# A change to a kernel

A Trainium2 kernel in raw Bass. Each change is traced through the code before it is run; then its result is given, and at the end why.

## The inputs

From the reference program:

~~~python
kernel_name = 'mk_gnn_ffn_d1_gnn_r32_29fac0'
~~~

The reference program's inputs, by name, type and shape:

~~~text
x: float32 [3125, 256]
src: int32 [50000]
dst: int32 [50000]
edge_weight: float32 [50000]
L0_gnn_W: float32 [256, 256]
L0_gnn_b: float32 [256]
L0_ffn_sW1: float32 [256, 256]
L0_ffn_sb1: float32 [256]
L0_ffn_sW2: float32 [256, 128]
L0_ffn_sb2: float32 [128]
L0_ffn_sW3: float32 [128, 256]
L0_ffn_sb3: float32 [256]
L0_ffn_eW1: float32 [4, 256, 128]
L0_ffn_eb1: float32 [4, 128]
L0_ffn_eW2: float32 [4, 128, 64]
L0_ffn_eb2: float32 [4, 64]
L0_ffn_eW3: float32 [4, 64, 256]
L0_ffn_eb3: float32 [4, 256]
L0_ffn_gW: float32 [256, 4]
L0_ffn_gb: float32 [4]
~~~

## The kernel

This version passes the check below. Parts that the changes do not touch are left out, as marked.

~~~python
from collections import namedtuple
from contextlib import ExitStack
import concourse.bass as bass
from concourse import mybir
P = 128
F32 = mybir.dt.float32
I32 = mybir.dt.int32
ALU = mybir.AluOpType
ACT = mybir.ActivationFunctionType
AX_X = mybir.AxisListType.X
LN_EPS = 1e-5
N_NODES, N_EDGES, D = 3125, 50000, 256
KD = D // P
N_TILES = -(-N_NODES // P)
TAIL = N_NODES - (N_TILES - 1) * P
PAIR = 2 * P
# ... lines 17 to 19 left out
COLS = 392
# ... lines 21 to 29 left out
BATCH = 12
QUADS = 3
N_BATCHES = -(-G_CHUNKS // BATCH)
BASES = 4 * N_BATCHES
BELOW = MARGIN
REACH = STEP * (BATCH - 1) + 2 * MARGIN + STEP
RAW_BATCHES = 2
RING = 3
KEEP = 6
ROW_SLOTS = RING * BATCH
WIN = 5
HI = N_TILES
GROUP = 4
BLOCK = 16
STEPS_A, STEPS_B, LOOK = 7, 8, 12
THRESH = STEPS_A * STEPS_B
# ... lines 46 to 52 stand in the diff
REC0 = [sum(LOADED[:v]) for v in range(len(DENSE))]
N_WINDOWS = sum(LOADED)
LAST_PAD = N_NODES - 1 + WIN
CHECK0 = G_NODES // STEP - 5
N_CHECK = N_CHUNKS - CHECK0
assert N_EDGES == N_NODES * P // STEP and max(WINDOWS) < THRESH
def chunk_at(b, pos):
    order = [TRIPLE * g + i for i in range(TRIPLE) for g in range(4)]
    order = [j for j in order if b * BATCH + j < G_CHUNKS]
    return order[pos]
def batch_size(b):
    return min(BATCH, G_CHUNKS - b * BATCH)
def quad(b, i):
    return [(pos, chunk_at(b, pos)) for pos in range(batch_size(b)) if chunk_at(b, pos) % TRIPLE == i]
def batches_of(u):
    lo, hi = u.tile * P, u.tile * P + u.tok
    step = STEP * BATCH
# ... lines 70 to 75 stand in the diff
def block_of(v, g):
    return [(w, t0 // BLOCK) for w, t0, _ in BLOCKS].index((v, g * GROUP // BLOCK))
# ... lines 78 to 88 stand in the diff
        pieces += [("mult", v, h) for h in range(HI)]
    names = ("lin", "turn", "l1a", "l1b", "l1c", "l2", "tgt", "spr", "l3")
    waiting = {"G": list(GATHERED), "D": list(DENSE)}
    open_units, merged = [], []
    def put(engine, at, *item):
        orders[engine].append((at, len(orders[engine]), item))
    def after(item, plus=0.0):
        return done[item] + plus if item in done else 1e9
    def batch_ready(b):
        t = gather[b]
        if b > 0:
            t = max(t, after(("batch", b - 1), 0.9))
# ... lines 101 to 103 left out
    def data_ready(u):
        if u.kind == "G":
            return after(("batch", batches_of(u)[-1]), 0.9)
# ... lines 107 to 110 left out
    def step_ready(name, u):
        q = units.index(u)
        before = units[q - 1] if q else None
        def free(step, plus):
            return after((step, before), plus) if before else 0.0
        return {"lin": lambda: max(after(("merge", u), 0.9) if u.kind == "G" else 0.0, free("lin", 0.8)),
                "turn": lambda: max(after(("lin", u), 3.6), free("tgt", 0.6)),
                "l1a": lambda: max(after(("turn", u), 0.8), free("l2", 1.3)),
                "l1b": lambda: 0.0,
                "l1c": lambda: after(("l1a", u), 1.0),
                "l2": lambda: after(("l1c", u), 1.0),
                "tgt": lambda: after(("l1a", u), 5.0),
                "spr": lambda: max(after(("tgt", u), 0.6), free("l3", 0.8)),
                "l3": lambda: max(after(("spr", u), 1.0), after(("l2", u), 1.9))}[name]()
    def piece_ready(item):
# ... lines 126 to 132 stand in the diff
        if h:
            return 0.0
        t = after(("build", max(k for k, (w, g) in enumerate(GROUPS) if w == v)), 1.0)
        return max(t, after(("lin", DENSE[v - 1]))) if v else t
    def cost(item):
        name = item[0]
        if name in ("batch", "build"):
            return 1.65 if name == "batch" else 1.13
        u = DENSE[item[1]] if name == "mult" else item[1]
        half = u.tok / PAIR
# ... lines 143 to 145 left out
    while batches or pieces or open_units or waiting["G"] or waiting["D"]:
        ready = []
        if batches:
            ready.append((batch_ready(*batches[0]), 0, ("batch",) + batches[0]))
        for rank, (u, left) in enumerate(open_units):
            ready.append((step_ready(left[0], u), 2 + rank, (left[0], u)))
        if len(open_units) < 2:
            for u in [waiting[kind][0] for kind in "DG" if waiting[kind]]:
                ready.append((start_ready(u), 1, ("merge" if u.kind == "G" else "lin", u)))
        if pieces:
            ready.append((piece_ready(pieces[0]), 9, pieces[0]))
        now = max(now, min(r[0] for r in ready))
        _, _, item = min((r for r in ready if r[0] <= now), key=lambda r: (r[1], r[0]))
        name, of = item[0], item[1]
        if name == "batch":
            batches.pop(0)
        elif name in ("build", "mult"):
            pieces.pop(0)
        elif of not in units:
            units.append(of)
            waiting[of.kind].pop(0)
            open_units.append((of, list(names if name == "merge" else names[1:])))
        else:
            left = next(l for u, l in open_units if u == of)
            left.pop(0)
            open_units = [(u, l) for u, l in open_units if l]
        begin, now = now, now + cost(item)
        done[item] = now
        put("pe", begin, *item)
        if name == "batch":
            b = of
            put("dve", max(after(("batch", b - RING), 0.05) if b >= RING else 0.0, begin - 6.0),
                "select", b)
            put("dve", max([begin - 5.0] + ([done[("merge", u)] + 0.05 for u in users_of(b - KEEP)]
                                            if b >= KEEP else [])), "place", b)
            put("act", now + 0.1, "windows", b)
        elif name == "build":
            v, g = GROUPS[of]
            if g * GROUP % BLOCK == 0:
                put("dve", max(0.0, begin - 5.5), "records", block_of(v, g))
# ... lines 186 to 191 stand in the diff
        elif name == "merge":
            put("act", now + 0.1, "sums", of)
        elif name == "lin":
            put("dve", begin - 2.0, "bias", of)
            put("dve", now + 0.1, "residual", of)
            put("act", now + 1.7, "std", of)
            put("dve", now + 2.2, "norm", of)
        elif name == "turn":
            put("act", now + 0.1, "xt", of)
        elif name == "l1a":
            put("dve", begin + 0.5, "route", of)
            put("act", begin + 1.2, "ex", of)
            put("dve", begin + 2.6, "rank", of)
            put("act", now + 0.1, "h1a", of)
            put("act", max(now + 0.2, begin + 3.6), "gex", of)
            put("dve", max(now + 0.3, begin + 4.6), "mix", of)
        elif name == "l1b":
            put("act", max(now + 0.1, done[("l1a", of)] + 0.9), "h1b", of)
        elif name == "l1c":
            put("act", max(now + 0.1, done[("l1a", of)] + 1.5), "h1", of)
        elif name == "l2":
            put("act", now + 0.1, "h2", of)
        elif name == "tgt":
            put("dve", now + 0.1, "turned", of)
        elif name == "spr":
            put("dve", max(now + 0.1, done[("l2", of)] + 1.0), "weigh", of)
        elif name == "l3":
            put("dve", now + 0.1, "finish", of)
    return {e: [item for _, _, item in sorted(o, key=lambda r: r[:2])] for e, o in orders.items()}, units
ORDER, UNITS = schedule()
class WorkingSet:
    pass
def build(nc, x, src, src_tail, dst, dst_tail, nxt, nxt_tail, wgt, wgt_tail, rec, gnn_wt, gnn_b, sw1,
          ew1, b1, sw2, ew2, b2, sw3, ew3, b3, gate_w, gate_b, out, force_general=False):
    table = nc.dram_tensor("normalised_rows", [N_NODES, D], F32)
    assert len(UNITS) == len(GATHERED) + len(DENSE)
    assert any(unit.tok == PAIR for unit in UNITS[:UNITS.index(DENSE[-1])])
    with ExitStack() as ctx:
        def sb(name, shape, dt=F32):
            return ctx.enter_context(nc.sbuf_tensor(name, shape, dt))
        def bank(name):
# ... lines 233 to 235 left out
        x_sb = sb("x_sb", [P, N_TILES, D])
        xn_all = sb("xn_all", [P, N_TILES, D])
# ... lines 238 to 248 left out
        src_first = sb("src_first", [P, RAW_BATCHES * BATCH], I32)
        src_all = sb("src_all", [P, COLS], I32)
        dst_i = sb("dst_i", [P, COLS], I32)
# ... lines 252 to 254 left out
        w_all = sb("w_all", [P, COLS])
        starts = sb("starts", [P, COLS])
        rel = sb("rel", [P, BASES, TRIPLE])
        posn = sb("posn", [P, N_BATCHES])
        batch_at = sb("batch_at", [P, N_BATCHES])
        in_window = sb("in_window", [P, 1])
        slots = sb("slots", [P, SLOT])
        faults = sb("faults", [P, 8])
        fault = sb("fault", [P, 1])
        worst = sb("worst", [1, 1])
# ... lines 265 to 270 stand in the diff
        rows = sb("rows", [P, ROW_SLOTS, D])
        select = sb("select", [P, RING, BATCH, SLOT])
        windows = sb("windows", [P, KEEP, D])
        place = sb("place", [P, KEEP, REACH])
        records = sb("records", [P, N_WINDOWS + GROUP, 3], I32)
        hi_i = sb("hi_i", [P, N_WINDOWS], I32)
        lo_i = sb("lo_i", [P, N_WINDOWS], I32)
        hi_f = sb("hi_f", [P, N_WINDOWS])
        lo_f = sb("lo_f", [P, N_WINDOWS])
        wn_f = sb("wn_f", [P, N_WINDOWS])
        low_1h = sb("low_1h", [P, RING, GROUP, P])
        high_1h = sb("high_1h", [P, RING, GROUP, HI])
        node_1h = sb("node_1h", [P, RING, GROUP, WIN])
        high_node = sb("high_node", [P, RING, GROUP, HI, WIN])
        dense = sb("dense", [P, HI, max(WINDOWS) * WIN])
# ... lines 286 to 292 stand in the diff
        top_row = sb("top_row", [P, P])
        ones = sb("ones", [P, P])
        before = sb("before", [P, E, E])
        owner = sb("owner", [P, 2, P])
        gnn_wt_sb = sb("gnn_wt_sb", [P, KD, D])
        gnn_b_sb = sb("gnn_b_sb", [P, D])
        sw1_sb = sb("sw1_sb", [P, KD, D])
        ew1_sb = sb("ew1_sb", [P, KD, E, P])
# ... lines 301 to 304 left out
        sw3_sb = sb("sw3_sb", [P, D])
        ew3_sb = sb("ew3_sb", [P, 2, D])
        b3_sb = sb("b3_sb", [P, D])
        gate_w_sb = sb("gate_w_sb", [P, KD, E])
        gate_b_sb = sb("gate_b_sb", [P, E])
        sums = [sb(f"sums{k}", [P, KD, PAIR]) for k in range(2)]
        u = WorkingSet()
        u.x1 = [sb(f"x1_{k}", [P, 2, D]) for k in range(2)]
# ... lines 313 to 316 left out
        u.xn = sb("xn", [P, 2, D])
        u.xt = sb("xt", [P, KD, PAIR])
# ... lines 319 to 335 left out
        u.mix_t = sb("mix_t", [P, PAIR])
        u.h1 = sb("h1", [P, H1, PAIR])
        u.h2 = sb("h2", [P, 3, PAIR])
        u.y = sb("y", [P, 2, D])
# ... lines 340 to 345 left out
        window_ps = bank("window_ps")
# ... lines 347 to 351 left out
        u.hid_ps = [bank(f"hid{k}_ps") for k in range(2)]
# ... lines 353 to 356 left out
        groups = [(4 * g, 4) for g in range(6)] + [(N_TILES - 1, 1)]
        s_x = [sem(f"s_x{g}") for g in range(len(groups))]
# ... lines 359 to 376 left out
        s_normed_v = sem("s_normed_v")
# ... lines 378 to 383 left out
        s_row_normed_v = sem("s_row_normed_v")
# ... lines 385 to 391 left out
        s_smaller_n = sem("s_smaller_n")
        s_counted = sem("s_counted")
        s_begin = sem("s_begin")
# ... lines 395 to 400 left out
        s_table = sem("s_table")
# ... lines 402 to 406 left out
        s_windows = sem("s_windows")
        s_merged = sem("s_merged")
        s_records = [sem(f"s_records{i}") for i in range(len(BLOCKS))]
# ... lines 410 to 423 left out
            "ahead tied tied_before glow gex order rank kept ktotal kinv mix mix_turned mixt "
            "h1a h1b h1 l2 h2 spread mixed end y").split()
        s = {n: sem("ffn_" + n) for n in steps_of_unit}
        s_l1 = [sem(f"s_l1_{k}") for k in range(3)]
        s_held = {n: sem(f"s_held_{n}") for n in ("pool", "pe", "dve")}
        s_gen_rows = [sem(f"s_gen_rows{j}") for j in range(GEN)]
        s_gen_idx = sem("s_gen_idx")
        s_gen_rel = sem("s_gen_rel")
# ... lines 432 to 439 stand in the diff
            return [min(unit.tok - t * P, P) for t in range(unit.T)]
        def stores_of(unit):
            return 1 if unit.tok % P == 0 else 2
        def stores_before(n):
            return sum(stores_of(unit) for unit in UNITS[:n])
        def gathered_before(n):
            return sum(unit.kind == "G" for unit in UNITS[:n])
        def rows_wait(b, i):
            return 16 * sum(len(quad(c, i)) for c in range(b % RING, b + 1, RING))
        @block.sync
        def _(sp):
            sp.dma_start(src_first[:, :], src[:, 0:RAW_BATCHES * BATCH]).then_inc(s_first_src, 16)
            sp.dma_start(dst_i[:, CHECK0:N_CHUNKS - 1], dst[:, CHECK0:N_CHUNKS - 1]).then_inc(s_dense_edges, 16)
            for g, (t0, n) in enumerate(groups):
                if n == 4:
                    sp.dma_start(x_sb[:, t0:t0 + n, :],
                                 x[t0 * P:(t0 + n) * P, :].rearrange("(t p) d -> p t d", p=P)
                                 ).then_inc(s_x[g], 16)
                    if g == 3:
                        sp.dma_start(dst_i[:, 0:CHECK0], dst[:, 0:CHECK0]).then_inc(s_edges, 16)
                else:
                    sp.wait_ge(s_pad, 1)
                    sp.dma_start(x_sb[0:TAIL, t0, :], x[t0 * P:N_NODES, :]).then_inc(s_x[g], 16)
            sp.dma_start(nxt_i[:, 0:N_CHECK - 1], nxt[:, CHECK0:N_CHUNKS - 1]).then_inc(s_nxt, 16)
            sp.dma_start(src_all[:, 0:N_CHUNKS - 1], src).then_inc(s_src, 16)
            sp.dma_start(w_all[:, 0:N_CHUNKS - 1], wgt).then_inc(s_wgt, 16)
            def load(dst_ap, src_ap):
                sp.dma_start(dst_ap, src_ap).then_inc(s_w, 16)
            def load_records(i):
                v, t0, n = BLOCKS[i]
                if t0 == 0:
                    sp.wait_ge(s_begin_i, v + 1)
                with sp.Fori(0, n, GROUP) as t:
                    _, begins = nc.values_load_multi_w_load_instructions(
                        begin_i[0:1, v, bass.ds(t + t0, GROUP)], engines=[sp.engine], min_val=0,
                        max_val=N_EDGES - P, skip_runtime_bounds_check_because=
                        "VectorE takes the minimum with the last begin, and counts are not negative")
                    for k, at in enumerate(begins):
                        sp.dma_start(records[:, bass.ds(t + (REC0[v] + t0 + k), 1), :].rearrange(
                            "p t c -> p (t c)"), rec[bass.ds(at, P), :]).then_inc(s_records[i], 16)
            def load_weights():
                sp.wait_ge(s_pad, 2)
                load(gnn_b_sb[:, :], gnn_b.to_broadcast([P, D]))
# ... lines 483 to 494 left out
            def store(n):
                unit = UNITS[n]
                sp.wait_ge(s["y"], n + 1)
                whole, at = unit.tok // P, unit.tile * P
                sp.dma_start(out[at:at + whole * P, :].rearrange("(t p) d -> p t d", p=P),
                             u.y[:, 0:whole, :]).then_inc(s_out, 16)
                if whole < unit.T:
# ... lines 502 to 510 stand in the diff
                    stored += 1
            for n in range(stored, len(UNITS)):
                store(n)
            sp.wait_ge(s_out, 16 * stores_before(len(UNITS)))
            for i in range(len(BLOCKS)):
                sp.wait_ge(s_records[i], 16 * BLOCKS[i][2])
        @block.gpsimd
        def _(pool):
            pool.iota(starts[:, :], pattern=[[STEP, COLS]], base=-MARGIN, channel_multiplier=0,
# ... lines 520 to 538 left out
            for b in range(RAW_BATCHES):
                for i in range(QUADS):
                    for pos, j in quad(b, i):
                        c = b * BATCH + j
                        pool.indirect_dma_start(
                            rows[:, b * BATCH + pos, :], None, x[:, :],
# ... lines 545 to 547 left out
            pool.wait_ge(s_table, 16 * len(groups))
            pool.wait_ge(s_flag, 1)
            with pool.If(pool.value_load(flag[0:1, 0:1], min_val=0, max_val=1)):
                for b in range(RAW_BATCHES, N_BATCHES):
                    for i in range(QUADS):
                        slot = b % RING * QUADS + i
                        if b >= RING:
                            pool.wait_ge(s_used[slot], b // RING)
                        for pos, j in quad(b, i):
                            c = b * BATCH + j
                            pool.indirect_dma_start(
                                rows[:, b % RING * BATCH + pos, :], None, table[:, :],
                                bass.IndirectOffsetOnAxis(ap=src_all[:, c:c + 1], axis=0)
# ... lines 561 to 567 stand in the diff
                    for j in range(GEN):
                        pool.indirect_dma_start(
                            rows[:, j, :], None, table[:, :],
                            bass.IndirectOffsetOnAxis(ap=src_now[:, j:j + 1], axis=0)
                        ).then_inc(s_gen_rows[j], 16)
        @block.scalar
        def _(act):
            last_chunk = slice(N_CHUNKS - 1, N_CHUNKS)
            act.wait_ge(s_pad, 1)
            act.dma_start(dst_i[0:TAIL_EDGES, last_chunk], dst_tail).then_inc(s_dense_edges, 16)
            act.dma_start(nxt_i[0:TAIL_EDGES, N_CHECK - 1:N_CHECK], nxt_tail).then_inc(s_nxt, 16)
            act.dma_start(w_all[0:TAIL_EDGES, last_chunk], wgt_tail).then_inc(s_wgt, 16)
            act.dma_start(src_all[0:TAIL_EDGES, last_chunk], src_tail).then_inc(s_src, 16)
# ... lines 581 to 587 stand in the diff
                else:
                    act.dma_start(table[t0 * P:N_NODES, :], xn_all[0:TAIL, t0, :]).then_inc(s_table, 16)
            def normalise_rows(b):
                c = slice(b * BATCH, (b + 1) * BATCH)
                act.wait_ge(s_row_var, b + 1)
# ... lines 593 to 599 stand in the diff
            for g, (t0, n) in enumerate(groups):
                r = P if n == 4 else TAIL
                act.wait_ge(s_var0, g + 1)
                act.activation(std0[0:r, t0:t0 + n], mv0[0:r, t0:t0 + n, 1], ACT.Sqrt,
                               bias=eps[0:r, :]).then_inc(s_std0, 1)
                if g:
                    store_table(g - 1)
                act.wait_ge(s_shift0, g + 1)
                for t in range(t0, t0 + ACT_TILES[g]):
# ... lines 609 to 611 left out
            store_table(len(groups) - 1)
            for b in range(RAW_BATCHES):
                normalise_rows(b)
            def copy_windows(b):
                full = P if batch_size(b) == BATCH else SLOT * len(quad(b, 0))
# ... lines 617 to 619 left out
                act.activation(windows[0:full, b % KEEP, :], window_ps[0:full, 0:D],
                               ACT.Copy).then_inc(s_windows, 1)
# ... lines 622 to 632 left out
            def copy_sums(n):
                unit = UNITS[n]
                if unit.kind == "G":
# ... lines 636 to 664 left out
            def relu1(q, k):
# ... lines 666 to 669 left out
                for m in (2 * k, 2 * k + 1):
                    last = act.activation(u.h1[:, m, 0:tok],
                                          by_half(u.hid_ps[k % 2])[:, m % 2, 0:tok],
                                          ACT.Relu, bias=b1_sb[:, m:m + 1])
                last.then_inc(s[("h1a", "h1b", "h1")[k]], 1)
            def relu2(q):
# ... lines 676 to 679 left out
                act.activation(u.h2[:, 0, 0:tok], u.hid_ps[1][:, 0:tok], ACT.Relu,
                               bias=b2_sb[:, 0:1])
                for k in range(2):
                    last = act.activation(u.h2[:, 1 + k, 0:tok],
                                          by_half(u.hid_ps[0])[:, k, 0:tok],
# ... lines 685 to 687 left out
            with act.If(act.value_load(flag[0:1, 0:1], min_val=0, max_val=1)):
                for name, what in ORDER["act"]:
                    q = UNITS.index(what) if what in UNITS else what
# ... lines 691 to 706 left out
                    else:
                        relu1(q, ("h1a", "h1b", "h1").index(name))
# ... lines 709 to 711 left out
                    copy_turned(q)
                    gates_exp(q)
                    relu1(q, 0)
                    weights_exp(q)
                    relu1(q, 1)
                    relu1(q, 2)
                    relu2(q)
        @block.tensor
# ... lines 720 to 726 stand in the diff
            pe.wait_ge(s_edge, 1)
            pe.matmul(u.tok_ps[:, 0:BASES], top_row[:, :],
                      dst_f[:, 0:BASES * TRIPLE:TRIPLE], start=True, stop=True)
            for g in range(4):
                last = pe.matmul(u.mid_ps[SLOT * g:SLOT * (g + 1), 0:N_BATCHES], top_row[:, 0:SLOT],
                                 dst_f[:, TRIPLE * g:BASES * TRIPLE:BATCH], start=True, stop=True)
            last.then_inc(s_base, 1)
# ... lines 734 to 741 stand in the diff
                if b:
# ... lines 743 to 749 stand in the diff
                    for pos, j in quad(b, i):
                        g = j // TRIPLE
                        final = b * BATCH + j + 1 == G_CHUNKS or i == TRIPLE - 1
                        last = pe.matmul(window_ps[SLOT * g:SLOT * (g + 1), 0:D],
                                         select[:, b % RING, j, :],
                                         rows[:, b % RING * BATCH + pos, :], start=(i == 0), stop=final)
                    last.then_inc(s_used[b % RING * QUADS + i], 1)
            def merge(n):
                unit = UNITS[n]
                mine = batches_of(unit)
                pe.wait_ge(s_windows, mine[-1] + 1)
# ... lines 761 to 764 left out
                for b in mine:
                    full = P if batch_size(b) == BATCH else SLOT * len(quad(b, 0))
                    at = STEP * BATCH * b - BELOW
                    lo, hi = max(lo_node, at), min(lo_node + unit.tok, at + REACH)
                    for k in range(KD):
                        last = pe.matmul(
                            gathered_ps[:, k * PAIR + lo - lo_node:k * PAIR + hi - lo_node],
# ... lines 772 to 787 left out
            def multiply(v, h):
                if h == 0:
                    pe.wait_ge(s_build_copied, sum(w <= v for w, _ in GROUPS))
                    if v:
                        pe.wait_ge(s_copied["D"], v)
                tok = DENSE[v].tok
                for k in range(KD):
                    last = pe.matmul(dense_ps[:, k * PAIR:k * PAIR + tok],
# ... lines 796 to 800 left out
            def linear(q, ready, count):
# ... lines 802 to 804 left out
                pe.wait_ge(ready, count)
                if q:
                    pe.wait_ge(s["x1"], q)
                for t, r in enumerate(rows_of(unit)):
                    for k in range(KD):
                        last = pe.matmul(gathered_ps[0:r, t * D:(t + 1) * D],
# ... lines 811 to 813 left out
            def turn(q):
# ... lines 815 to 817 left out
                for t in range(UNITS[q].T):
                    for k in range(KD):
                        last = pe.transpose(u.mid_ps[:, k * PAIR + t * P:k * PAIR + (t + 1) * P],
# ... lines 821 to 830 left out
            def layer1(q, b):
# ... lines 832 to 836 left out
                for m in (2 * b, 2 * b + 1):
                    for k in range(KD):
                        w = sw1_sb[:, k, m * P:(m + 1) * P] if m < 2 else ew1_sb[:, k, m - 2, :]
                        last = pe.matmul(by_half(u.hid_ps[b % 2])[:, m % 2, 0:tok],
# ... lines 841 to 843 left out
            def layer2(q):
                tok = UNITS[q].tok
                pe.wait_ge(s["h1"], q + 1)
                for k in range(KD):
                    pe.matmul(u.hid_ps[1][:, 0:tok], sw2_sb[:, k, :], u.h1[:, k, 0:tok],
                              start=(k == 0), stop=(k == KD - 1))
                for e in range(E):
                    low = 64 * (e % 2)
                    last = pe.matmul(by_half(u.hid_ps[0])[low:low + 64, e // 2, 0:tok],
# ... lines 853 to 869 left out
            def layer3(q):
                pe.wait_ge(s["mixed"], q + 1)
                for t, r in enumerate(rows_of(UNITS[q])):
                    o = u.tok_ps[0:r, t * D:(t + 1) * D]
                    c = slice(t * P, t * P + r)
                    pe.matmul(o, u.h2[:, 0, c], sw3_sb[:, :], start=True, stop=False)
                    for k in range(2):
                        pe.matmul(o, u.h2[:, 1 + k, c], ew3_sb[:, k, :], start=False, stop=False)
                    last = pe.matmul(o, u.mix_t[:, c], b3_sb[:, :], start=False, stop=True)
                last.then_inc(s["end"], 1)
            with pe.If(pe.value_load(flag[0:1, 0:1], min_val=0, max_val=1)):
                for name, what, *more in ORDER["pe"]:
# ... lines 882 to 887 stand in the diff
                        build_group(q)
                    elif name == "mult":
                        multiply(q, more[0])
                    elif name == "lin":
                        linear(q, s_copied[what.kind], what.i + 1)
                    elif name == "turn":
                        turn(q)
                    elif name == "l1a":
# ... lines 896 to 899 left out
                    elif name == "l1c":
                        layer1(q, 2)
                    elif name == "l2":
                        layer2(q)
                    elif name == "tgt":
                        turn_gates(q)
                    elif name == "spr":
                        spread(q)
# ... lines 908 to 913 stand in the diff
                    pe.sem_inc(s_held["pe"], 1)
                    with pe.Fori(0, N_TILES) as t:
                        step = g * N_TILES + t + 1
                        pe.wait_ge(s_gen_sel, step)
                        for k in range(KD):
                            for j in range(GEN):
                                last = pe.matmul(agg_ps[:, k, 0:P],
                                                 rows[:, j, k * P:(k + 1) * P],
# ... lines 922 to 936 left out
        def _(dve):
# ... lines 938 to 942 left out
            dve.memset(dst_i[:, N_CHUNKS - 1:COLS], LAST_PAD)
            dve.memset(nxt_i[:, N_CHECK - 1:N_CHECK], LAST_PAD)
            dve.memset(src_all[:, N_CHUNKS - 1:COLS], N_NODES - 1)
            dve.memset(w_all[:, N_CHUNKS - 1:COLS], 0.0)
# ... lines 947 to 951 left out
            dve.memset(ones[:, :], 1.0)
# ... lines 953 to 958 left out
            def statistics(g):
                t0, n = groups[g]
# ... lines 961 to 969 left out
            def reciprocals(g):
                t0, n = groups[g]
# ... lines 972 to 978 left out
                for t in range(t0 + ACT_TILES[g], t0 + n):
                    last = dve.tensor_scalar(xn_all[:, t, :], x_sb[:, t, :], mv0[:, t, 0:1],
                                             rstd0[:, t:t + 1], ALU.subtract, ALU.mult)
                if n > ACT_TILES[g]:
                    last.then_inc(s_normed_v, 1)
            def rulers():
                dve.wait_ge(s_const, 3)
                dve.tensor_scalar(steps5[:, :], iota[:, 0:THRESH], float(WIN), None,
                                  ALU.mult).then_inc(s_steps5, 1)
                dve.tensor_scalar(batch_at[:, :], iota[:, 0:N_BATCHES], float(STEP * BATCH), None,
# ... lines 989 to 1002 left out
            def count_smaller(v):
                first = DENSE[v].tile * P
                if v:
                    dve.wait_ge(s_smaller_n, v)
                else:
                    dve.wait_ge(s_dense_edge, 1)
                    dve.wait_ge(s_steps5, 1)
                dve.tensor_scalar(thresholds[:, :], steps5[:, :], float(first), None,
                                  ALU.add).then_inc(s_smaller, 1)
                dve.wait_ge(s_smaller, 2 * v + 1)
                cols = dst_f[:, first // STEP - 4:PADDED]
                banded = bass.AP(cols.tensor, cols.offset,
                                 [list(cols.ap[0]), [STEPS_A * 0 + 5, STEPS_A], [0, STEPS_B], [1, LOOK]])
                limits = thresholds[:, :].rearrange("p (a b) -> p a b", a=STEPS_A).unsqueeze(3)
                dve.tensor_tensor(smaller[:, :, :].rearrange("p (a b) i -> p a b i", a=STEPS_A), banded,
                                  limits.to_broadcast([P, STEPS_A, STEPS_B, LOOK]),
                                  ALU.is_lt).then_inc(s_smaller, 1)
                dve.wait_ge(s_smaller, 2 * v + 2)
                dve.tensor_reduce(smaller_n[:, v, :], smaller[:, :, :], AX_X,
                                  ALU.add).then_inc(s_smaller_n, 1)
            def begin_windows(v):
                first = DENSE[v].tile * P
                skipped = float(P * (first // STEP - 4))
                dve.wait_ge(s_counted, v + 1)
                dve.scalar_tensor_tensor(
# ... lines 1028 to 1034 stand in the diff
                dve.tensor_scalar(begin_i[:, v, :], begin_f[:, v, :], skipped, float(N_EDGES - P),
                                  ALU.add, ALU.min).then_inc(s_begin_i, 1)
            def edge_places():
                dve.wait_ge(s_edge, 1)
                dve.wait_ge(s_base, 1)
                dve.scalar_tensor_tensor(
                    out=rel[:, :, :], in0=dst_f[:, 0:BASES * TRIPLE].rearrange("p (w t) -> p w t", t=TRIPLE),
                    scalar=(SLOT - 1) / 2,
# ... lines 1043 to 1073 left out
            def choose_path():
                dve.wait_ge(s_fault_t, 1)
                dve.tensor_reduce(worst[:, :], u.mid_ps[0:1, 0:P], AX_X, ALU.max).then_inc(s_worst, 1)
                dve.wait_ge(s_worst, 1)
                dve.tensor_scalar(flag[:, :], worst[:, :], -1.0e9 if force_general else 0.25, None,
                                  ALU.is_lt).then_inc(s_flag, 1)
            def row_statistics(b):
                c = slice(b * BATCH, (b + 1) * BATCH)
                for i in range(QUADS):
                    dve.wait_ge(s_rows[b * QUADS + i], rows_wait(b, i))
# ... lines 1084 to 1089 stand in the diff
                    last = dve.bn_aggr(row_mv[:, j, :], row_stats[:, j, :])
                last.then_inc(s_row_var, 1)
            def row_shifts(b):
                c = slice(b * BATCH, (b + 1) * BATCH)
                dve.wait_ge(s_row_std, b + 1)
                dve.reciprocal(row_rstd[:, c], row_std[:, c]).then_inc(s_row_rstd, 1)
                dve.wait_ge(s_row_rstd, b + 1)
# ... lines 1097 to 1106 stand in the diff
            count_smaller(0)
            statistics(1)
            reciprocals(0)
            begin_windows(0)
            for g in range(2, len(groups)):
                statistics(g)
                reciprocals(g - 1)
# ... lines 1114 to 1129 stand in the diff
                        dve.wait_ge(s_used[b % RING * QUADS + i], b // RING)
                n = batch_size(b)
                if b == 0:
                    dve.wait_ge(s_wgt, 16 * 2)
                c = slice(b * BATCH, b * BATCH + n)
                chosen = select[:, b % RING, 0:n, :]
                shape = [P, n, SLOT]
                dve.tensor_tensor(chosen, slots[:, :].unsqueeze(1).to_broadcast(shape),
# ... lines 1138 to 1149 left out
            def split_records(i):
                v, t0, n = BLOCKS[i]
                c = slice(REC0[v] + t0, REC0[v] + t0 + n)
# ... lines 1153 to 1163 left out
                dve.scalar_tensor_tensor(out=wn_f[:, c], in0=wn_f[:, c], scalar=float(DENSE[v].tile * P),
                                         in1=steps5[:, t0:t0 + n], op0=ALU.subtract,
                                         op1=ALU.subtract).then_inc(s_parts, 1)
            def onehots(k):
                v, g = GROUPS[k]
                n = min(GROUP, WINDOWS[v] - g * GROUP)
                c = slice(REC0[v] + g * GROUP, REC0[v] + g * GROUP + n)
# ... lines 1171 to 1190 left out
            def add_bias(q):
                unit = UNITS[q]
                if q == 0:
                    dve.wait_ge(s_w, 16 * N_LOADS)
                    dve.wait_ge(s_normed, len(groups))
                xq = x_sb[:, unit.tile:unit.tile + unit.T, :]
                dve.tensor_tensor(xq, xq, gnn_b_sb[:, :].unsqueeze(1).to_broadcast([P, unit.T, D]),
# ... lines 1198 to 1307 left out
                unit = UNITS[q]
                if q >= 2:
                    dve.wait_ge(s["lin"], q - 1)
                at = unit.tile * P
                dve.tensor_copy(sums[q % 2][:, :, 0:unit.tok],
                                agg_all[:, :, at:at + unit.tok]).then_inc(s_combined, 1)
            with dve.If(dve.value_load(flag[0:1, 0:1], min_val=0, max_val=1)):
                for name, what in ORDER["dve"]:
# ... lines 1316 to 1321 stand in the diff
                        split_records(q)
                    elif name == "onehot":
                        onehots(q)
                    elif name == "bias":
                        add_bias(q)
                    elif name == "residual":
                        residual(q)
                    elif name == "norm":
# ... lines 1330 to 1332 left out
                    elif name == "rank":
                        rank(q)
                    elif name == "mix":
                        mix(q)
                    elif name == "turned":
                        keep_turned(q)
                    elif name == "weigh":
                        weigh(q)
# ... lines 1341 to 1346 stand in the diff
                dve.memset(agg_all[:, :, :], 0.0).then_inc(s_gen_add, 1)
                with dve.Fori(0, COLS // GEN) as g:
                    dve.wait_ge(s_gen_add, g * N_TILES + 1)
                    c = bass.ds(g * GEN, GEN)
                    dve.tensor_copy(w_now[:, :], w_all[:, c])
                    dve.tensor_copy(rel_now[:, :], dst_f[:, c]).then_inc(s_gen_rel, 1)
                    dve.tensor_copy(src_now[:, :], src_all[:, c]).then_inc(s_gen_idx, 1)
                    with dve.Fori(0, N_TILES) as t:
# ... lines 1355 to 1369 left out
                dve.wait_ge(s_gen_add, (COLS // GEN) * N_TILES + 1)
# ... lines 1371 to 1381 left out
def kernel(x, src, dst, edge_weight, L0_gnn_W, L0_gnn_b, L0_ffn_sW1, L0_ffn_sb1, L0_ffn_sW2,
# ... lines 1383 to 1398 left out
    ew3 = np.asarray(L0_ffn_eW3).reshape(2, P, D).transpose(1, 0, 2)
# ... lines 1400 to 1416 left out
    out = nc.dram_tensor("out", (N_NODES, D), F32, kind="ExternalOutput").ap()
    build(nc, *args, out)
    return run_bass_kernel_spmd(nc, [arrays], core_ids=[0]).results[0]["out"]
~~~

## The check

Each version is built for the chip and then run in the instruction-level simulator with its race detector on. The run must end, and the outputs must be finite and agree with the reference within bounds. A version can fail by a data race, a semaphore race, a deadlock, NaN or inf, wrong values, a read of memory that it has not written, or a refusal by the build. The simulator fills memory that was never written with NaN and refuses most reads of bytes that still belong to an earlier tile.

## Change 1, to the kernel above

~~~diff
--- before.py
+++ after.py
@@ -46,7 +46,8 @@
 PADDED = 408
 FAR = 1.0e6
 Unit = namedtuple("Unit", "kind i tile T tok")
-GATHERED = [Unit("G", 0, 0, 1, P)] + [Unit("G", i, 2 * i - 1, 2, PAIR) for i in range(1, 10)]
+GATHERED = [Unit("G", 0, 0, 1, P)] + [Unit("G", i, 2 * i - 1, 2, PAIR) for i in range(1, 9)]
+GATHERED += [Unit("G", 9, 17, 1, P), Unit("G", 10, 18, 1, P)]
 DENSE = [Unit("D", 0, 19, 2, PAIR), Unit("D", 1, 21, 2, PAIR), Unit("D", 2, 23, 2, P + TAIL)]
 WINDOWS = [-(-u.tok // WIN) for u in DENSE]
 LOADED = [-(-n // GROUP) * GROUP for n in WINDOWS]
@@ -70,6 +71,7 @@
     return [b for b in range(N_BATCHES) if step * b - BELOW < hi and step * b - BELOW + REACH > lo]
 def users_of(b):
     return [u for u in GATHERED if b in batches_of(u)]
+COUNT_AT = 5
 GROUPS = [(v, g) for v in range(len(DENSE)) for g in range(-(-WINDOWS[v] // GROUP))]
 BLOCKS = [(v, t0, min(BLOCK, LOADED[v] - t0)) for v in range(len(DENSE))
           for t0 in range(0, LOADED[v], BLOCK)]
@@ -78,11 +80,12 @@
 def schedule():
     orders = {n: [] for n in ("pe", "act", "dve")}
     done, units = {}, []
-    now, clock, gather = 34.0, 3.4, {}
+    now, clock, gather = 40.0, 37.0, {}
     batches = [(b,) for b in range(N_BATCHES)]
     for b, i in [(b, i) for b in range(N_BATCHES) for i in range(QUADS)]:
-        clock += 1.25 * len(quad(b, i))
-        gather[b] = clock + 3.0 if b >= RAW_BATCHES else 37.0 + 5.0 * b
+        if b >= RAW_BATCHES:
+            clock += 1.3 * len(quad(b, i))
+        gather[b] = clock + 2.8 if b >= RAW_BATCHES else 44.0 + 3.0 * b
     pieces = []
     for v in range(len(DENSE)):
         pieces += [("build", k) for k, (w, g) in enumerate(GROUPS) if w == v]
@@ -126,7 +129,7 @@
         if item[0] == "build":
             k = item[1]
             v, g = GROUPS[k]
-            t = 24.0 + 0.75 * (REC0[v] + g // 4 * BLOCK + BLOCK)
+            t = 32.0 + 0.75 * (REC0[v] + g // 4 * BLOCK + BLOCK)
             t = max(t, after(("build", k - 1), 1.6)) if k else t
             return max(t, after(("mult", v - 1, HI - 1))) if v and g == 0 else t
         _, v, h = item
@@ -186,6 +189,11 @@
             put("dve", max(after(("build", of - RING), 0.05) if of >= RING else 0.0, begin - 4.0),
                 "onehot", of)
             put("act", now + 0.1, "built", of)
+            if of == COUNT_AT:
+                for w in range(1, len(DENSE)):
+                    put("dve", begin - 3.9, "count", w)
+                    put("pe", now, "counted", w)
+                    put("dve", now + 0.1, "begin", w)
         elif name == "mult":
             if item[2] == HI - 1:
                 put("act", now + 0.1, "sums", DENSE[of])
@@ -265,6 +273,7 @@
         flag = sb("flag", [1, 1], I32)
         steps5 = sb("steps5", [P, THRESH])
         thresholds = sb("thresholds", [P, THRESH])
+        smaller = sb("smaller", [P, THRESH, LOOK])
         smaller_n = sb("smaller_n", [P, len(DENSE), THRESH])
         begin_f = sb("begin_f", [P, len(DENSE), THRESH])
         begin_i = sb("begin_i", [P, len(DENSE), THRESH], I32)
@@ -286,7 +295,6 @@
         dense_flat = dense[:, :, :].rearrange("p h n -> p (h n)")
         away, crowded = dense_flat[:, 0:COLS], dense_flat[:, COLS:COLS + N_CHECK]
         falling = dense_flat[:, COLS + N_CHECK:COLS + 2 * N_CHECK]
-        smaller = dense_flat[:, 2 * COLS:2 * COLS + THRESH * LOOK].rearrange("p (n i) -> p n i", i=LOOK)
         ident = sb("ident", [P, P])
         iota = sb("iota", [P, REACH])
         part = sb("part", [P, 1])
@@ -432,8 +440,8 @@
         s_gen_sel = sem("s_gen_sel")
         s_gen_sum = sem("s_gen_sum")
         s_gen_add = sem("s_gen_add")
-        ACT_TILES = (3, 3, 3, 3, 3, 3, 1)
-        ACT_ROWS = 8
+        ACT_TILES = (3, 3, 4, 4, 4, 4, 1)
+        ACT_ROWS = (12, 8)
         N_LOADS = 13
         block = ctx.enter_context(nc.Block())
         def rows_of(unit):
@@ -502,9 +510,11 @@
                     sp.dma_start(out[N_NODES - TAIL:N_NODES, :],
                                  u.y[0:TAIL, whole, :]).then_inc(s_out, 16)
             load_records(0)
+            load_records(1)
+            sp.wait_ge(s_table, 16 * len(groups))
             load_weights()
             stored = 0
-            for i in range(1, len(BLOCKS)):
+            for i in range(2, len(BLOCKS)):
                 load_records(i)
                 if i in (4, 7, 8, 9):
                     store(stored)
@@ -561,7 +571,7 @@
                             ).then_inc(s_rows[slot], 16)
             with pool.Else():
                 pool.wait_ge(s_row_normed, RAW_BATCHES)
-                pool.wait_ge(s_row_normed_v, RAW_BATCHES)
+                pool.wait_ge(s_row_normed_v, 1)
                 with pool.Fori(0, COLS // GEN) as g:
                     pool.wait_ge(s_gen_idx, g + 1)
                     pool.sem_inc(s_held["pool"], 1)
@@ -581,7 +591,7 @@
             def store_table(g):
                 t0, n = groups[g]
                 act.wait_ge(s_normed, g + 1)
-                act.wait_ge(s_normed_v, min(g + 1, 6))
+                act.wait_ge(s_normed_v, min(g + 1, 2))
                 if n == 4:
                     act.dma_start(table[t0 * P:(t0 + n) * P, :].rearrange("(t p) d -> p t d", p=P),
                                   xn_all[:, t0:t0 + n, :]).then_inc(s_table, 16)
@@ -593,7 +603,7 @@
                 act.activation(row_std[:, c], row_mv[:, c, 1], ACT.Sqrt,
                                bias=eps[:, :]).then_inc(s_row_std, 1)
                 act.wait_ge(s_row_shift, b + 1)
-                for j in range(b * BATCH, b * BATCH + ACT_ROWS):
+                for j in range(b * BATCH, b * BATCH + ACT_ROWS[b]):
                     last = act.activation(rows[:, j, :], rows[:, j, :], ACT.Identity,
                                           bias=row_shift[:, j:j + 1], scale=row_rstd[:, j:j + 1])
                 last.then_inc(s_row_normed, 1)
@@ -720,7 +730,7 @@
         def _(pe):
             def count(v):
                 pe.wait_ge(s_smaller_n, v + 1)
-                pe.matmul(u.hid_ps[v % 2][:, v * THRESH:(v + 1) * THRESH], ones[:, :],
+                pe.matmul(window_ps[:, D + v * THRESH:D + (v + 1) * THRESH], ones[:, :],
                           smaller_n[:, v, :], start=True, stop=True).then_inc(s_counted, 1)
             pe.wait_ge(s_pad, 2)
             count(0)
@@ -734,8 +744,6 @@
             pe.wait_ge(s_const, 7)
             pe.wait_ge(s_fault, 1)
             pe.transpose(u.mid_ps[0:1, 0:P], fault[:, :], ident[:, :]).then_inc(s_fault_t, 1)
-            for v in range(1, len(DENSE)):
-                count(v)
             pe.wait_ge(s_flag, 1)
             def select_batch(b):
                 pe.wait_ge(s_select, b + 1)
@@ -743,7 +751,8 @@
                     pe.wait_ge(s_windows, b)
                 if b < RAW_BATCHES:
                     pe.wait_ge(s_row_normed, b + 1)
-                    pe.wait_ge(s_row_normed_v, b + 1)
+                    if ACT_ROWS[b] < BATCH:
+                        pe.wait_ge(s_row_normed_v, 1)
                 for i in range(QUADS):
                     pe.wait_ge(s_rows[b % RING * QUADS + i], rows_wait(b, i))
                 for i in range(QUADS):
@@ -882,6 +891,8 @@
                     q = UNITS.index(what) if what in UNITS else what
                     if name == "batch":
                         select_batch(q)
+                    elif name == "counted":
+                        count(q)
                     elif name == "merge":
                         merge(q)
                     elif name == "build":
@@ -908,6 +919,8 @@
                     else:
                         layer3(q)
             with pe.Else():
+                for v in range(1, len(DENSE)):
+                    count(v)
                 with pe.Fori(0, COLS // GEN) as g:
                     for j in range(GEN):
                         pe.wait_ge(s_gen_rows[j], 16 * (g + 1))
@@ -1028,7 +1041,7 @@
                     out=begin_f[:, v, :].rearrange("p (a b) -> p a b", a=STEPS_A),
                     in0=iota[:, 0:STEPS_A].unsqueeze(2).to_broadcast([P, STEPS_A, STEPS_B]),
                     scalar=float(P * 5),
-                    in1=u.hid_ps[v % 2][:, v * THRESH:(v + 1) * THRESH].rearrange(
+                    in1=window_ps[:, D + v * THRESH:D + (v + 1) * THRESH].rearrange(
                         "p (a b) -> p a b", a=STEPS_A),
                     op0=ALU.mult, op1=ALU.add).then_inc(s_begin, 1)
                 dve.wait_ge(s_begin, v + 1)
@@ -1084,6 +1097,8 @@
                     for pos, _ in quad(b, i):
                         j = b * BATCH + pos
                         last = dve.bn_stats(row_stats[:, j, :], rows[:, j, :])
+                    if b == 0 and i == 0:
+                        choose_path()
                 last.then_inc(s_row_stats, 1)
                 dve.wait_ge(s_row_stats, b + 1)
                 for j in range(b * BATCH, (b + 1) * BATCH):
@@ -1097,10 +1112,11 @@
                 dve.scalar_tensor_tensor(out=row_shift[:, c], in0=row_mv[:, c, 0], scalar=-1.0,
                                          in1=row_rstd[:, c], op0=ALU.mult,
                                          op1=ALU.mult).then_inc(s_row_shift, 1)
-                for j in range(b * BATCH + ACT_ROWS, (b + 1) * BATCH):
+                for j in range(b * BATCH + ACT_ROWS[b], (b + 1) * BATCH):
                     last = dve.tensor_scalar(rows[:, j, :], rows[:, j, :], row_mv[:, j, 0:1],
                                              row_rstd[:, j:j + 1], ALU.subtract, ALU.mult)
-                last.then_inc(s_row_normed_v, 1)
+                if ACT_ROWS[b] < BATCH:
+                    last.then_inc(s_row_normed_v, 1)
             rulers()
             dense_edge_floats()
             statistics(0)
@@ -1114,16 +1130,9 @@
             edge_floats()
             reciprocals(len(groups) - 1)
             edge_places()
-            row_statistics(0)
-            choose_path()
-            row_shifts(0)
-            for b in range(1, RAW_BATCHES):
+            for b in range(RAW_BATCHES):
                 row_statistics(b)
                 row_shifts(b)
-            for v in range(1, len(DENSE)):
-                count_smaller(v)
-            for v in range(1, len(DENSE)):
-                begin_windows(v)
             def selectors(b):
                 if b >= RING:
                     for i in range(QUADS):
@@ -1316,6 +1325,10 @@
                     q = UNITS.index(what) if what in UNITS else what
                     if name == "select":
                         selectors(q)
+                    elif name == "count":
+                        count_smaller(q)
+                    elif name == "begin":
+                        begin_windows(q)
                     elif name == "place":
                         placement(q)
                     elif name == "records":
@@ -1341,6 +1354,9 @@
                     else:
                         finish(q)
             with dve.Else():
+                for v in range(1, len(DENSE)):
+                    count_smaller(v)
+                    begin_windows(v)
                 dve.wait_ge(s_src, 16 * 2)
                 dve.wait_ge(s_wgt, 16 * 2)
                 dve.wait_ge(s_table, 16 * len(groups))
~~~

### Trace

1. Hunks in order.
- GATHERED: G9 is split into two one-tile units, tiles 17 and 18.
- `COUNT_AT = 5`; the constants in `schedule()` change; piece times use 32.0.
- After build 5, `count`, `counted` and `begin` are put for w = 1, 2.
- `smaller` gets its own SBUF tensor; the alias in `dense_flat` goes.
- `ACT_TILES` and `ACT_ROWS` change, with the waits on `s_normed_v` and `s_row_normed_v`.
- SP: `load_records(1)` and a wait on `s_table` precede the weights; the loop starts at 2.
- `count` and `begin_windows` move from `u.hid_ps[v % 2]` to `window_ps` columns D+56v.
- PE, DVE: counts 1 and 2 move into the ordered path and both Else branches; `choose_path` moves into `row_statistics(0)`.

2. Units. G8 is tiles 15 and 16, G9 is 17, G10 is 18, D0 starts at 19. No tile is missed or doubled. `stores_of` gives 1 for tok 128, and `whole = 1`, `unit.T = 1`, so no tail store is issued. The store total is computed from UNITS, so it follows.

3. ACT_TILES. Groups 0 and 1 have n = 4 > 3 and increment `s_normed_v`; groups 2 to 5 have 4 = 4, and group 6 has 1 = 1. The total is 2. `store_table(g)` waits `min(g + 1, 2)`: 1, 2, 2, and so on. Tiles of later groups all belong to ACT, covered by `s_normed`. Closed.

4. ACT_ROWS = (12, 8). For b = 0 the DVE loop is empty and the increment is skipped, so an unset `last` is not touched. For b = 1, four rows on DVE give one increment. PE waits 1 only for b = 1, and Pool's Else waits 1. All twelve rows of batch 0 are ACT's, under `s_row_normed` 1. Closed.

5. `smaller`. 56 * 12 * 4 = 2688 bytes per partition. The write by `tensor_tensor` precedes the reduce under `s_smaller` 2v + 2. The old alias would have met `dense` while builds fill it, so the new tensor is what makes the late count safe. The next count's overwrite waits `s_smaller_n` v. The sum of all tensors cannot be formed, and the growth is small.

6. Does SP deadlock? WINDOWS are 52, 52, 37; LOADED 52, 52, 40; BLOCKS number 4, 4, 3. `load_records(4)` waits `s_begin_i` 2, made by begin(1) after PE has issued build 5. Build 5 is (v 0, g 5), block 5*4//16 = 1, and blocks 0 and 1 are loaded earliest. The `s_table` wait depends on ACT, which needs nothing from the weights before its stores. `load_records(8)` needs `s_begin_i` 3, from the same place. `store(3)` at i = 9 stands before block 10, whose first build comes after about 146 in the model, and behind the last `mult` of v = 1; G2's last batch 6 is gathered near 118. No cycle is found.

7. `choose_path` after the first quad of statistics waits `s_fault_t`, produced by PE after `s_fault` and the constants. PE waits for `s_flag` only afterwards. In the printed lines nothing in that PE prefix needs batch 0 statistics. Closed. The removed PE loop `count(v)` before `s_flag` also frees PE from waiting on counts 1 and 2 there.

8. Dispatch. `what` is the integer 1 or 2, not in UNITS, so q is that integer. On PE, `counted` 1 and 2 are put at `now`, behind build 5 and before the next item by index. On DVE both `count` items carry begin - 3.9 and both `begin` items carry now + 0.1. So DVE runs count 1, count 2, then begin 1, begin 2.

9. Columns of `window_ps`: 256 + 56*3 = 424, at most 512, so the bank holds it and the bytes of batches (0:256) and counts do not overlap. The `start=True` of a count clears has_written bits of the whole bank and all quadrants, as the Trainium skill's PSUM page states. It is issued between whole batches, each of which starts its own groups with i == 0, so no open sum is damaged. Values stay right on that ground.

10. Is the bank shared in time? Count 1 and count 2 now write the same bank; before, v = 1 wrote `hid_ps[1]` and v = 2 wrote `hid_ps[0]`. The waits of `count(2)` are `s_smaller_n` >= 3 only. DVE has reached 3 before it enters begin(1). begin(1) waits `s_counted` >= 2, which count(1) gives, and then reads `window_ps[:, 312:368]`. Nothing makes PE's count(2), writing `window_ps[:, 368:424]` on all 128 partitions, wait for that read; nothing makes begin(1) wait for `s_counted` 3. These are a TensorE write and a VectorE read in one bank and every quadrant, unordered. The PSUM page says such a pair at disjoint columns still collides.

11. Second place: the batch after the counts. `select_batch(b)` waits `s_select`, `s_windows` (ACT's copy), rows. Its select on DVE is put about 6 before the batch begins, here behind begin(1) and begin(2) in DVE's order. No printed PE line waits `s_begin` or `s_begin_i`. The wait on `s_select` still keeps PE from writing `window_ps[..., 0:D]` while DVE reads the count columns. In the other direction, ACT's `copy_windows` of the last batch may still read while count(1) writes; `count` has no `s_windows` wait, though the left-out waits of the build step may order that one.

12. Else branches: DVE does count 1, begin 1, count 2, begin 2, so `s_smaller_n` 3 comes after begin(1) and its read has been issued and signalled through `s_begin`. That path is ordered. count(0) and begin(0) likewise lie before the first batch through later DVE signals.

13. Weighing. Sums, units, semaphore totals and SP's order hold. What remains is the bank shared without order between PE's count(2) and DVE's begin(1). It is unordered on every schedule that `ORDER` gives, and values would otherwise agree. The forecast is a bank conflict reported by the race check, with some doubt as to how it treats disjoint columns.

Verdict before the run: it fails with a data race (chance of passing: 27 in 100).

### Result

The version failed with a data race.

~~~text
PsumBankConflict: PSUM bank conflict (core 0): DVE READ(window_ps) and the earlier PE WRITE(window_ps) both use PSUM bank 0, partitions 0-31, and nothing orders them: the earlier instruction is PE instruction #87 and engine DVE is only synchronized with PE instructions through #86.
Prior Instruction I-3082 :  PE Matmult wait:S[s_smaller_n]>=3 out=[dt.float32@window_ps_set+368:[[512, 128], [1, 56]]] in=[dt.float32@smaller_n_set+112:[[168, 128], [1, 56]], dt.float32@ones_set:[[128, 128], [1, 128]]] start_tensor_calc=True stop_tensor_calc=True tile_size=(128, 128) tile_position=(0, 0)  update:S[s_counted]++1
Current Instruction I-5797 : DVE TensorScalarPtr wait:S[s_counted]>=2 out=[dt.float32@begin_f_set+56:[[168, 128], [1, 56]]] in=[dt.float32@iota_set:[[152, 128], [1, 7], [0, 8]], 640, dt.float32@window_ps_set+312:[[512, 128], [1, 56]]] op0=AluOpType.mult reverse0=False op1=AluOpType.add reverse1=False apply_transpose=False is_tensor_scalar_addr=False is_scalar_tensor_tensor=True is_tensor_tensor_scan=False negate_second_output=False  update:S[s_begin]++1
~~~

## Trying a fix

Step 10 found it: PE #87, `count(2)`, writes `window_ps` from 368 while DVE's `begin_windows(1)` reads from 312, synchronised only through #86. PE is to await each begin's read, and await `s_windows` before counting.

~~~diff
--- before.py
+++ after.py
@@ -893,5 +893,9 @@
                         select_batch(q)
                     elif name == "counted":
+                        place_in_order = ORDER["pe"].index((name, q))
+                        pe.wait_ge(s_windows, sum(
+                            step[0] == "batch" for step in ORDER["pe"][:place_in_order]))
                         count(q)
+                        pe.wait_ge(s_begin, q + 1)
                     elif name == "merge":
                         merge(q)
~~~

PE now passes `count(1)` only after ACT has copied every earlier batch, and leaves each count only after DVE has signalled its read through `s_begin`. Both DVE counts precede begin 1, and the Else branches stay as they are. The new risk is a deadlock if a DVE item ordered before begin 1 or 2 needs a later PE step; the printed times show none. A second fault in left-out lines, hidden by the first, also remains possible. Chance of passing: 79 in 100.

The patched version passed the check.

The run confirms that the patched version passes; it was not run on a chip. The patch cures the fault by real order. After count 1 or 2 PE stands still until DVE has read, even where its next item leaves `window_ps` alone, so that overlap is given up. The added `s_windows` wait was not tested alone and may repeat an order that left-out lines give.

## Why change 1 failed

The rule is that two engines may not use one PSUM bank and quadrant at once, even at disjoint columns; the Trainium skill's PSUM page states it. Before the change, `u.hid_ps[v % 2]` put counts 1 and 2 in different banks, and DVE ran both begins before the ordered path.

On a chip (not run) the page gives `PSUM_COLLISION` and mostly wrong reader data if the accesses overlap. count(2) directly follows the matmul that releases the read, so overlap is likely, and `begin_i` supplies DMA addresses.

The trace in hindsight. Step 10 decided it. The result settles the doubt in step 13 about disjoint columns: the checker rejects them too. Step 11's second place, the next batch, was not reported by the failing run. The patched version has `pe.wait_ge(s_begin, q + 1)` after each count on the ordered path, and it waits on `s_windows` before them against ACT's copy. Whether the left-out waits already ordered that copy stays open.

To carry over. When results that lay in separate PSUM banks are moved into one bank, check every access by one engine, read or write, against every access by another in the same quadrants of that bank, even at disjoint columns. A semaphore count that covers only the reader's own data does not by itself order the next write to the bank.
